# A change to a kernel

A Trainium2 kernel in raw Bass. Each change is traced through the code before it is run; then its result is given, and at the end why.

## The inputs

The reference program's inputs, by name, type and shape:

~~~text
x: float32 [512, 512]
src: int32 [8704]
dst: int32 [8704]
edge_type_4: int32 [8704]
edge_weight: float32 [8704]
L0_gnn_Wqkv: float32 [1536, 512]
L0_gnn_bqkv: float32 [1536]
L0_gnn_Wo: float32 [512, 512]
L0_gnn_bo: float32 [512]
L0_gnn_W1: float32 [512, 512]
L0_gnn_b1: float32 [512]
L0_gnn_g1: float32 [512]
L0_gnn_beta1: float32 [512]
L0_gnn_g2: float32 [512]
L0_gnn_beta2: float32 [512]
L1_gnn_W: float32 [512, 512]
L1_gnn_b: float32 [512]
L2_gnn_self_W: float32 [512, 512]
L2_gnn_self_b: float32 [512]
L2_gnn_rel_W: float32 [4, 512, 512]
L2_gnn_rel_b: float32 [4, 512]
L2_gnn_ln1_w: float32 [512]
L2_gnn_ln1_b: float32 [512]
L2_gnn_W1: float32 [512, 1024]
L2_gnn_b1: float32 [1024]
L2_gnn_W2: float32 [1024, 512]
L2_gnn_b2: float32 [512]
L2_gnn_ln2_w: float32 [512]
L2_gnn_ln2_b: float32 [512]
L3_gnn_Wq: float32 [512, 512]
L3_gnn_Wk: float32 [512, 512]
L3_gnn_Wv: float32 [512, 512]
L3_gnn_Wo: float32 [512, 512]
L3_gnn_ln1_g: float32 [512]
L3_gnn_ln1_b: float32 [512]
L3_gnn_ln2_g: float32 [512]
L3_gnn_ln2_b: float32 [512]
L3_gnn_W1: float32 [512, 256]
L3_gnn_b1: float32 [256]
L3_gnn_W2: float32 [256, 512]
L3_gnn_b2: float32 [512]
~~~

## The kernel

This version passes the check below. Parts that the changes do not touch are left out, as marked.

~~~python
from contextlib import ExitStack
import numpy as np
import concourse.bass as bass
from concourse import mybir
F32, F32R = mybir.dt.float32, mybir.dt.float32r
F16, BF16 = mybir.dt.float16, mybir.dt.bfloat16
I32, U32, I16 = mybir.dt.int32, mybir.dt.uint32, mybir.dt.int16
ALU = mybir.AluOpType
ACT = mybir.ActivationFunctionType
AX_X = mybir.AxisListType.X
P = 128
N = 512
D = 512
T = N // P
K = D // P
# ... lines 16 to 20 left out
HEADS = 8
HD = D // HEADS
ITEMS = HEADS * T
# ... lines 24 to 38 left out
WEIGHTS = ([("w0_q", K, D), ("w0_k", K, D), ("w0_v", K, D), ("w0_o", K, D), ("w0_1", K, D), ("w1", K, D), ("w2_self", K, D)]
# ... lines 40 to 42 left out
W = {name: n for n, (name, _, _) in enumerate(WEIGHTS)}
QUARTERS = [(n, k) for n, (name, ks, _) in enumerate(WEIGHTS) for k in range(ks) if name != "w0_k"]
def psum_plan():
    plan, used = {}, [0] * 8
    def use(name, bank):
        plan[name] = (bank, used[bank])
        used[bank] += 1
    def attention(a):
        for m in range(ITEMS):
            use(("score", a, m), m % 4)
            use(("probT", a, m), 4 + m % 3)
        for p in range(HEADS // 2):
            use(("mix", a, p), 7 if p < 3 else 3)
    def tiles(name, first, n=4):
        for i in range(n):
            use((name, i), first + i % 4)
    for s in range(2):
# ... lines 60 to 66 stand in the diff
    tiles("turn0", 4)
    tiles("countsT", 0)
    tiles("f0", 4)
    tiles("z1", 0)
    tiles("g1", 4)
    tiles("turn1", 0)
    for r in range(4):
        for i in range(4):
            use(("msg", r, i), 4 + i)
    tiles("self2", 0)
    tiles("agg2", 0)
    tiles("turn2", 4)
    tiles("hid2", 0, 8)
    tiles("f2", 4)
# ... lines 81 to 87 stand in the diff
    tiles("hid3", 0, 4)
    tiles("f3", 4)
    return plan
# ... lines 91 to 93 left out
BATCHES = ITEMS // 4
# ... lines 95 to 97 left out
W_LAST = {"w0_q": ("q0", 3), "w0_k": ("k0", 3), "w0_v": ("v0", 3), "w0_o": ("o0", 3), "w0_1": ("f0", 3), "w1": ("g1", 3),
          "w2_self": ("self2", 3), **{f"w2_rel{r}": ("msg", r, 3) for r in range(4)}, "w2_1a": ("hid2", 3), "w2_1b": ("hid2", 7), "w2_2a": ("f2", 3), "w2_2b": ("f2", 3),
          "w3_q": ("q3", 3), "w3_k": ("k3", 3), "w3_v": ("v3", 3), "w3_o": ("o3", 3), "w3_1": ("hid3", 3), "w3_2": ("f3", 3)}
def build(nc, x0, x0t, edges, edge_rows, edge_w, weights, rows_of, cols_of, rel_b, ident_d, iota_d, later_d, out):
# ... lines 102 to 104 left out
    with ExitStack() as ctx:
# ... lines 106 to 118 left out
        bank = [ctx.enter_context(nc.psum_tensor(f"bank{b}", [P, 512], F32)) for b in range(8)]
        ident = sb("ident", [P, P], F32)
        early = region([("iota", [P, 2 * N], F16)], [("call_b", [P, 2, N], I16)])
        iota = early["iota"]
        ident_r = sb("ident_r", [P, P], F32R)
# ... lines 124 to 160 left out
        second = sb("second", [P, 1], F32)
# ... lines 162 to 173 left out
        hidden, rows, whole, counts0, minus, offset = (ab[k] for k in ("hidden", "rows", "whole", "counts0", "minus", "offset"))
# ... lines 175 to 196 left out
        normed = [sem(f"normed{L}") for L in range(10)]
# ... lines 198 to 203 left out
        def wait_freed(eng, name):
            b, n = PLAN[name]
            eng.wait_ge(free[b], n + 1)
        def frees(ins, name):
            ins.then_inc(free[PLAN[name][0]], 1)
            return ins
        def ps(name):
            return bank[PLAN[name][0]]
        def chainer(eng, semaphore):
            count = [0]
            def link(ins):
                count[0] += 1
                ins.then_inc(semaphore, 1)
                eng.wait_ge(semaphore, count[0])
# ... lines 218 to 223 left out
        def _(sp_):
# ... lines 225 to 230 left out
            eng.dma_start(ident[:], ident_d).then_inc(s["ld_ident"], 16)
            eng.wait_ge(s["rows_clear"], 1)
            for n, name in enumerate(("b0_o", "b0_1", "b2_self", "b2_2")):
                eng.dma_start(rows[32 * n:32 * n + 2, :], rows_of[name].to_broadcast([2, D])).then_inc(s["ld_bias"], 16)
# ... lines 235 to 237 left out
            def raw(q):
                n, k = QUARTERS[q]
# ... lines 240 to 248 left out
            eng.dma_start(y[:], weights["w0_k"].rearrange("(k p) n -> p k n", p=P)).then_inc(s["ld_k"], 16)
# ... lines 250 to 256 left out
                eng.wait_ge(scattered[k], 16 * len(range(k, CHUNKS, WINDOW)))
            eng.dma_start(nbias[:], by_tile(bias_dram)).then_inc(s["bias_loaded"], 16)
# ... lines 259 to 265 stand in the diff
                    eng.wait_ge(s["res_ready"], T)
                    load_par(1, "b1")
                    eng.wait_ge(normed[0], T)
# ... lines 269 to 275 left out
                if q == QUARTERS.index((7, 0)):
# ... lines 277 to 279 left out
            for i in range(T):
                if i < T - 2:
                    eng.wait_ge(normed[9], i + 1)
# ... lines 283 to 287 left out
        def _(pool):
            link = chainer(pool, s["pool_chain"])
            def cast(n):
                name, ks, width = WEIGHTS[n]
                if n >= WSLOTS:
                    before = WEIGHTS[n - WSLOTS][0]
                    wait_full(pool, W_LAST[before])
                pool.dma_start(wh[n % WSLOTS][:, 0:ks, 0:width], weights[name].rearrange("(k p) d -> p k d", p=P)).then_inc(s[f"cast{n % 2}"], 16)
            def low(n, parts=None):
                _, ks, width = WEIGHTS[n]
                if n >= 3:
                    pool.wait_ge(s[f"cast{n % 2}"], 16 * (n // 2 - (0 if n % 2 else 1)))
                for k in range(ks) if parts is None else parts:
                    q = QUARTERS.index((n, k))
                    pool.wait_ge(s[f"ld_w{q % 3}"], 16 * (q // 3 + 1))
                    if n < 3:
                        pool.wait_ge(s["w_high"], q + 1)
                    pool.tensor_tensor(wl[n % WSLOTS][:, k, 0:width], wraw[:, q % 3, 0:width], wh[n % WSLOTS][:, k, 0:width],
                                       ALU.subtract).then_inc(s["w_low"], 1)
            pool.memset(minus[:], -18.0).then_inc(s["centre_set"], 1)
            pool.memset(offset[:], 4736.0).then_inc(s["centre_set"], 1)
# ... lines 309 to 315 stand in the diff
                    pool.wait_ge(s["inverse"], c + 1)
                    pool.tensor_scalar(sp[m % SP][:], sp[m % SP][:], scale[:, c:c + 1], 1.0 if mask is None else mask(i), ALU.mult, ALU.mult)\
# ... lines 318 to 323 stand in the diff
                    pool.tensor_tensor(y[:, i, :], x[:, i, :], par[:, slot, :], ALU.add).then_inc(s["res_ready"], 1)
            pool.wait_ge(s["hot_ready"], 2)
            pool.memset(nbias[:], -8.0 * MASK).then_inc(s["bias_init"], 1)
            pool.wait_ge(s["bias_init"], 1)
            for i in range(T):
                link(pool.affine_select(out=nbias[:, i, :], in_=nbias[:, i, :], pattern=[[-1, N]], compare_op=ALU.not_equal,
                                        fill=0.0, base=P * i, channel_multiplier=1))
            pool.dma_start(by_tile(bias_dram), nbias[:]).then_inc(s["bias_cleared"], 16)
            for f in range(K):
                pool.wait_ge(s["x_high"], f + 1)
                pool.wait_ge(s["hot_ready"], RING + 1 + f)
                pool.tensor_tensor(tl[:, f, :], y[:, f, :], th[:, f, :], ALU.subtract).then_inc(s["x_low"], 1)
            pool.wait_ge(s["bias_cleared"], 16)
            for c in range(CHUNKS):
                if c in LOWS_AT:
                    low(*LOWS_AT[c])
# ... lines 340 to 342 left out
                    pool.wait_ge(scattered[c % WINDOW], 16 * (c // WINDOW))
                pool.indirect_dma_start(out=bias_dram, out_offset=bass.IndirectOffsetOnAxis(ap=cell_at[:, c:c + 1], axis=0),
# ... lines 345 to 361 stand in the diff
            pool.wait_ge(normed[3], T)
            low(8)
            cast(9)
            low(9)
            cast(10)
            low(10)
            cast(11)
            low(11)
            cast(12)
            low(12)
            pool.wait_ge(s["bias3_ready"], T)
            pool.wait_ge(ld_par[4], 32)
            for i in range(T):
                pool.tensor_tensor(y[:, i, :], x[:, i, :], par[:, 4, :], ALU.add).then_inc(s["res_ready"], 1)
            cast(13)
            pool.wait_ge(normed[4], T)
            low(13)
            cast(14)
            low(14)
            cast(15)
            low(15)
            cast(16)
            cast(17)
            pool.wait_ge(normed[6], T)
            low(16)
            low(17)
# ... lines 388 to 396 stand in the diff
        def _(pe):
            def begin(name):
                b, n = PLAN[name]
                if n:
                    pe.wait_ge(free[b], n)
            def finish(mm, name):
                mm.then_inc(full[PLAN[name][0]], 1)
            def bias(name, n):
                begin(name)
                pe.matmul(ps(name)[:], masks[:, n, :], add2[:], start=True, stop=False)
            def half_columns(name, w, count, t, src, ln, late):
                w_ready(w)
                for part in range(2):
                    cut = slice(2 * P * part, 2 * P * (part + 1))
                    turned(t, 2 * part)(0)
                    turned(t, 2 * part + 1)(0)
                    for f in range(count):
                        if part == 0:
                            begin((name, f))
                        for k in range(K):
                            weight_h, weight_l = w_tile(w, f)(k)
# ... lines 418 to 421 left out
                        if part == 1:
                            finish(mm, (name, f))
                        elif f in late:
                            turn(t, src, ln, late[f])
            def product(name, left, right, ks=K, start=True, stop=True, ready=None):
                for k in range(ks):
                    if ready is not None:
                        ready(k)
                    (ah, al), (bh, bl) = left(k), right(k)
                    pe.matmul(ps(name)[:], al, bh, start=start and k == 0, stop=False)
                    pe.matmul(ps(name)[:], ah, bl, start=False, stop=False)
                    mm = pe.matmul(ps(name)[:], ah, bh, start=False, stop=stop and k == ks - 1)
                return mm
            def w_ready(n):
                pe.wait_ge(s["w_low"], QUARTERS.index((n, WEIGHTS[n][1] - 1)) + 1)
            def w_tile(n, c=None):
                def get(k):
                    cut = slice(0, WEIGHTS[n][2]) if c is None else slice(c * P, (c + 1) * P)
                    return wh[n % WSLOTS][:, k, cut], wl[n % WSLOTS][:, k, cut]
                return get
            def t_tile(i=None):
                cut = slice(0, N) if i is None else slice(i * P, (i + 1) * P)
                return lambda k: (th[:, k, cut], tl[:, k, cut])
            def chunk(c, total_c, sweep, slot, names, last):
                pe.wait_ge(s["hot_ready"], total_c)
                for n, name in enumerate(names):
# ... lines 448 to 450 left out
                    if last:
                        finish(mm, name)
                if not last:
                    mm.then_inc(s[f"hot_used{sweep}"], 1)
            def sweep(w, blocks, before, names):
                for name in names:
                    begin(name)
# ... lines 458 to 467 left out
                else:
# ... lines 469 to 471 left out
                    for n, name in enumerate(names):
                        i, kind = n % T, n // T
                        for slot in range(RING - 2, RING):
                            mm = pe.matmul(ps(name)[:], hot[:, slot, 0, i * P:(i + 1) * P], hot[:, slot, 1 + kind, :],
# ... lines 476 to 487 stand in the diff
                    ready(i)
                    begin((name, i))
                    finish(product((name, i), t_tile(i), w_tile(w), ks), (name, i))
            def row_tile(name, i, w, add, ready):
                bias((name, i), add)
                finish(product((name, i), t_tile(i), w_tile(w), K, start=False, ready=ready), (name, i))
            def turn(t, src, ln, i):
                pe.wait_ge(normed[ln], i + 1)
                begin((f"turn{t}", i))
                for f in range(K):
                    mm = pe.transpose(ps((f"turn{t}", i))[:, f * P:(f + 1) * P], src[:, i, f * P:(f + 1) * P], ident[:])
                finish(mm, (f"turn{t}", i))
            def turned(t, i):
# ... lines 501 to 507 stand in the diff
                        if q >= ITEMS // 2:
                            break
                        if q % T == 0:
                            pe.wait_ge(s["q_ready"], first + q // T + 1)
                            pe.wait_ge(s["k_ready"], first + q // T + 1)
                        for part, (left, right) in enumerate(((ql, kh), (qh, kl), (qh, kh))):
                            for m in (2 * q, 2 * q + 1):
                                p, i, e, hd = item(m)
                                rows_ = slice(HD * e, HD * e + HD)
                                if part == 0:
                                    begin(("score", a, m))
                                mm = pe.matmul(ps(("score", a, m))[:], left[rows_, p, i * P:(i + 1) * P], right[rows_, p, :],
                                               start=part == 0, stop=part == 2)
                                if part == 2:
                                    finish(mm, ("score", a, m))
                    for t in range(4 * b - 4, 4 * b):
                        if 0 <= t < ITEMS:
                            pe.wait_ge(s["scaled"], base + t + 1)
                            begin(("probT", a, t))
# ... lines 527 to 532 stand in the diff
                        if j == 0:
                            for t in range(PAIR * p + PAIR - 3, PAIR * p + PAIR):
                                wait_freed(pe, ("probT", a, t))
                            if p == 0:
                                pe.wait_ge(s["v_ready"], v_done)
                            begin(name)
                        for e in range(2):
                            hd = 2 * p + e
                            mm = pe.matmul(ps(name)[HD * e:HD * e + HD, :], v[:, j, hd * HD:(hd + 1) * HD],
                                           probT[:, hd % 4, j, :], start=j == 0, stop=j == T - 1, skip_group_check=True)
                        if j == T - 1:
                            finish(mm, name)
            pe.wait_ge(s["centre_set"], 3)
            before = 0
            for c in range(2):
# ... lines 548 to 557 stand in the diff
            for i in range(T):
                row_tile("o0", i, 3, 0, mixed(0, i))
                if i >= 2:
                    turn(0, h, 0, i - 2)
            for i in range(T):
                begin(("countsT", i))
                pe.wait_ge(s["cpl_ready"], T)
                for j in range(T):
                    target, cut = ps(("countsT", i))[:, j * P:(j + 1) * P], slice(i * P, (i + 1) * P)
                    pe.matmul(target, cpl[:, j, cut], ident_r[:], start=True, stop=False)
                    mm = pe.matmul(target, cph[:, j, cut], ident_r[:], start=False, stop=True)
                finish(mm, ("countsT", i))
            w_ready(4)
# ... lines 571 to 576 left out
            def by_source(names, rowh, rowl, high, low, count, ready):
                for k in range(T):
                    ready(k)
                    for f in range(K):
                        if k == 0:
                            begin(names[f])
                        cut = slice(f * P, (f + 1) * P)
                        pe.matmul(ps(names[f])[:], rowl[:, k, cut], high[:, k, :], start=k == 0, stop=False)
                        pe.matmul(ps(names[f])[:], rowh[:, k, cut], low[:, k, :], start=False, stop=False)
                        mm = pe.matmul(ps(names[f])[:], rowh[:, k, cut], high[:, k, :], start=False, stop=k == T - 1)
                        if k == T - 1:
                            finish(mm, names[f])
            by_source([("z1", f) for f in range(K)], rowh1, rowl1, cph, cpl, 0,
                      lambda k: (pe.wait_ge(s["cpl_ready"], k + 1), pe.wait_ge(s["rowl_ready"], k + 1)))
            w_ready(5)
            for i in range(T):
                begin(("g1", i))
                finish(product(("g1", i), t_tile(i), w_tile(5), ready=(lambda k: wait_freed(pe, ("z1", k))) if i == 0 else None), ("g1", i))
# ... lines 595 to 633 left out
            w_ready(12)
            for f in range(4):
                name = ("hid2", 4 + f)
                begin(name)
                finish(product(name, w_tile(12, f), t_tile()), name)
            def first_half(i):
                name, cut = ("f2", i), slice(i * P, (i + 1) * P)
                bias(name, 3)
                product(name, lambda k: (hidh[:, k, cut], hidl[:, k, cut]), w_tile(13), K, start=False, stop=False,
                        ready=(lambda k: pe.wait_ge(s["hidl_ready"], k + 1)) if i == 0 else None)
            def second_half(i):
                name, cut = ("f2", i), slice(i * P, (i + 1) * P)
                finish(product(name, lambda k: (hidh[:, 4 + k, cut], hidl[:, 4 + k, cut]), w_tile(14), K, start=False,
                               ready=(lambda k: pe.wait_ge(s["hidl_ready"], 4 + k + 1)) if i == 0 else None), name)
            w_ready(13)
            first_half(0)
            first_half(1)
            w_ready(14)
# ... lines 652 to 659 left out
            w_ready(15)
            for i in range(T):
# ... lines 662 to 664 left out
                begin(("v3", i))
                turned(3, i)(0)
                finish(product(("v3", i), t_tile(i), w_tile(15), ready=third_turn if i == 2 else None), ("v3", i))
# ... lines 668 to 675 stand in the diff
                finish(product(("o3", i), t_tile(i), w_tile(18), ready=mixed(3, i)), ("o3", i))
                if i >= 2:
                    turn(4, h, 7, i - 2)
            w_ready(19)
            for part in range(2):
                cut = slice(2 * P * part, 2 * P * (part + 1))
                turned(4, 2 * part)(0)
                turned(4, 2 * part + 1)(0)
                for f in range(2):
                    name = ("hid3", 2 * part + f)
                    begin(name)
                    for k in range(K):
                        weight_h, weight_l = w_tile(19, f)(k)
# ... lines 689 to 692 left out
                    finish(mm, name)
                    if part == 0:
                        turn(4, h, 7, 2 + f)
            w_ready(20)
            pe.wait_ge(s["add2_ready"], 4)
            for i in range(T):
                name, cut = ("f3", i), slice(i * P, (i + 1) * P)
                bias(name, 0)
                finish(product(name, lambda k: (hidh[:, k, cut], hidl[:, k, cut]), w_tile(20), 2, start=False,
                               ready=(lambda k: pe.wait_ge(s["hidl_ready"], 8 + i + k + 1)) if i % 2 == 0 else None), name)
        @block.scalar
        def _(act):
            link = chainer(act, s["act_chain"])
            def load_par(slot, name):
                act.dma_start(par[:, slot, :], rows_of[name].to_broadcast([P, D])).then_inc(ld_par[slot], 16)
            def high(name, dst, semaphore):
                wait_full(act, name)
                act.copy(dst, ps(name)[:]).then_inc(semaphore, 1)
# ... lines 711 to 715 left out
            def deviation(L, i, t):
                c = 4 * L + i
                act.wait_ge(summed[L], i + 1)
                link(act.activation(waste[L > 3][:], t, ACT.Square, bias=neg[:, c:c + 1], accum_out=square[:, c:c + 1]))
                act.activation(std[:, c:c + 1], square[:, c:c + 1], ACT.Sqrt, bias=const[:, 0:1], scale=1 / D).then_inc(dev[L], 1)
            def normalise(L, i):
                c = 4 * L + i
# ... lines 723 to 729 stand in the diff
                    act.activation(sp[m % SP][:], sp[m % SP][:], ACT.Exp, bias=peak[:, c:c + 1], scale=-1.0,
                                   accum_out=total[:, c:c + 1]).then_inc(s["exped"], 1)
                def even_row(t):
                    p, i, e, hd = item(t)
                    if hd >= 4:
                        wait_full(act, ("mix", a, p - 2))
                    wait_full(act, ("probT", a, t))
                    frees(act.copy(probT[:, hd % 4, :, i * P:(i + 1) * P],
                                   ps(("probT", a, t))[:].rearrange("p (j n) -> p j n", j=T)), ("probT", a, t))
                for b in range(BATCHES + 1):
                    if b >= 5 and b % 2:
                        mixed(a, (b - 5) // 2)
                    if b < BATCHES:
                        exponent(4 * b)
                    if b:
                        even_row(4 * b - 4)
                    if b < BATCHES:
                        exponent(4 * b + 1)
                    if b:
                        even_row(4 * b - 2)
# ... lines 750 to 755 stand in the diff
                high(("mix", a, p), th[:, p, :], s["th_ready"])
            act.wait_ge(s["row_keys"], 1)
# ... lines 758 to 762 left out
            for k in range(4):
                cut = slice(k * E // 4, (k + 1) * E // 4)
                act.dma_start(keyb[:, cut], keys_dram[:, cut].to_broadcast([P, E // 4])).then_inc(ld_keys[k], 16)
            def weight_high(q):
                n, k = QUARTERS[q]
# ... lines 768 to 778 left out
            def nearest(source, slot, to):
                link(act.activation(whole[:, slot, :], source, ACT.Identity, bias=const[:, 1:2], scale=1 / BASE))
                act.activation(to, whole[:, slot, :], ACT.Identity, bias=const[:, 2:3]).then_inc(s["hi_ready"], 1)
            for i in range(T):
                wait_full(act, ("counts", 0, i))
                frees(act.copy(packed[:, i, :], ps(("counts", 0, i))[:]), ("counts", 0, i))
# ... lines 785 to 789 left out
            act.wait_ge(s["unpacked"], 8)
            for b in range(8):
                wait_full(act, ("counts", 1, b))
                if b >= 4:
                    act.wait_ge(s["unpacked"], 8 + b - 3)
                nearest(ps(("counts", 1, b))[:], b % 2, packed[:, b % 4, :])
            for f in range(K):
# ... lines 797 to 807 stand in the diff
                act.copy(cph[:, i, :], call_of[i // 2][:, i % 2, :]).then_inc(s["cph_ready"], 1)
            deviation(0, 0, h[:, 0, :])
# ... lines 810 to 814 left out
            for i in range(T):
                wait_full(act, ("countsT", i))
                frees(act.activation(nbias[:, i, :], ps(("countsT", i))[:], ACT.Identity, accum_out=deg[:, 1, i:i + 1]), ("countsT", i))
            for i in range(T):
                wait_freed(act, ("countsT", i))
                act.sem_inc(s["counts_back"], 1)
# ... lines 821 to 884 left out
            for f in range(8):
# ... lines 886 to 888 left out
                frees(act.activation(hidden[:, f % 4, :], ps(("hid2", f))[:], ACT.Gelu, bias=cols[:, 8 + f:9 + f]), ("hid2", f))
# ... lines 890 to 906 left out
            act.wait_ge(s["res_ready"], 2 * T)
            act.dma_start(par[0:2, 4, :], rows_of["b3_2"].to_broadcast([2, D])).then_inc(s["ld_bias"], 16)
# ... lines 909 to 917 stand in the diff
            turned(4, 0)
            deviation(7, 2, h[:, 2, :])
            turned(4, 1)
            deviation(7, 3, h[:, 3, :])
            def half_hidden(part, f):
                name, cut = ("hid3", 2 * part + f), slice(2 * P * part, 2 * P * (part + 1))
                wait_full(act, name)
                frees(act.activation(hidden[:, f, cut], ps(name)[:, 0:2 * P], ACT.Relu, bias=cols[:, 16 + f:17 + f]), name)
# ... lines 926 to 941 left out
        def _(dve):
            link = chainer(dve, s["dve_chain"])
            def low(name, dst, highs, count):
                dve.wait_ge(highs, count)
                frees(dve.tensor_tensor(dst[0], ps(name)[:] if dst[2] is None else dst[2](ps(name)[:]), dst[1], ALU.subtract), name)
            def turned(t, i):
                cut = slice(i * P, (i + 1) * P)
                low((f"turn{t}", i), (tl[:, :, cut], th[:, :, cut], lambda a: a.rearrange("p (f n) -> p f n", f=K)),
                    s["th_ready"], (4, 12, 16, 20, 28)[t] + i + 1)
            def sum_done(L, i):
                c = 4 * L + i
                dve.tensor_scalar(neg[:, c:c + 1], total_z[:, c:c + 1], -1 / D, None, ALU.mult).then_inc(summed[L], 1)
# ... lines 954 to 965 left out
            def affine(L, i, gain, add):
                nm, r = reciprocal_of(L, i)
                link(dve.scalar_tensor_tensor(out=h[:, i, :], in0=h[:, i, :], scalar=nm, in1=par[:, gain, :], op0=ALU.add, op1=ALU.mult))
                dve.scalar_tensor_tensor(out=h[:, i, :], in0=h[:, i, :], scalar=r, in1=par[:, add, :], op0=ALU.mult, op1=ALU.add)\
                    .then_inc(normed[L], 1)
# ... lines 971 to 977 left out
            def shift_of(L, i):
                c = 4 * L + i
                nm, r = reciprocal_of(L, i)
                dve.tensor_tensor(shift[:, c:c + 1], nm, r, ALU.mult).then_inc(shifted[L], 1)
            def standard(L, i):
                nm, r = reciprocal_of(L, i)
                dve.tensor_scalar(x[:, i, :], h[:, i, :], nm, r, ALU.add, ALU.mult).then_inc(normed[L], 1)
            dve.wait_ge(s["ld_edge"], 16)
            link(dve.tensor_copy(ef[:], ei[:]))
            src, dst, typ = ef[:, 0, :], ef[:, 1, :], ef[:, 2, :]
# ... lines 988 to 1001 left out
            def settle(c, group, half):
                dve.wait_ge(s["dups"], group * 2 + (half + 1))
                at = c + 2 * half
                dve.scalar_tensor_tensor(out=cell_at[:, bass.ds(at, 2)], in0=dup[:, bass.ds(at, 2)], scalar=OUT_OF_RANGE,
                                         in1=key[:, bass.ds(at, 2)], op0=ALU.mult, op1=ALU.add).then_inc(s["placed"], 1)
            def build_chunk(j, slot):
                dve.tensor_scalar(hot[:, slot, 0, :], iota[:, 0:N], ef[:, 0, bass.ds(j, 1)], None, ALU.is_equal)
                dve.tensor_scalar(hot[:, slot, 1:3, :].rearrange("p a n -> p (a n)"), iota[:], pair_dst[:, bass.ds(j, 1)],
                                  digit[:, bass.ds(j, 1)], ALU.is_equal, ALU.mult).then_inc(s["hot_ready"], 1)
# ... lines 1011 to 1027 left out
            dve.sem_inc(s["const_ready"], 1)
# ... lines 1029 to 1034 left out
            def bias_rows(raw, rows_, count):
                dve.tensor_copy(add2[rows_, :], raw).then_inc(s["add2_ready"], 1)
                dve.wait_ge(s["add2_ready"], count + 1)
                dve.scalar_tensor_tensor(out=add2[rows_, :], in0=add2[rows_, :].bitcast(F32), scalar=second[rows_, :], in1=raw, op0=ALU.mult,
                                         op1=ALU.add).then_inc(s["add2_ready"], 1)
            def build_masks():
                link(dve.tensor_scalar(masks[:].rearrange("p a n -> p (a n)"), iota[:, 0:4 * P], 0.0, None, ALU.mult))
                for n in range(4):
                    rows_ = slice(32 * n, 32 * n + 2)
                    dve.tensor_scalar(masks[rows_, n, :], iota[rows_, 0:P], 0.0, 1.0, ALU.mult, ALU.add).then_inc(s["masks_ready"], 1)
# ... lines 1045 to 1065 left out
            def rest_of(pair, tile, count):
                dve.wait_ge(s["hi_ready"], count)
                dve.scalar_tensor_tensor(out=counts0[:, pair, 0, tile, :], in0=counts0[:, pair, 1, tile, :], scalar=-BASE,
                                         in1=packed[:, 4 * pair:4 * pair + 4, :][:, tile, :], op0=ALU.mult, op1=ALU.add)\
                    .then_inc(s["unpacked"], 1)
# ... lines 1071 to 1079 left out
            def new_rest(b):
                name = ("counts", 1, b)
                dve.wait_ge(s["hi_ready"], 8 + b + 1)
                frees(dve.scalar_tensor_tensor(out=packed[:, 4 + b % 4, :], in0=packed[:, b % 4, :], scalar=-BASE, in1=ps(name)[:], op0=ALU.mult, op1=ALU.add), name)
            def both_sums(b):
                pair, i = b // 4, b % 4
                dve.scalar_tensor_tensor(out=counts[:, pair, 1, i, :], in0=packed[:, b % 4, :], scalar=2 * MIDDLE, in1=counts0[:, pair, 1, i, :],
                                         op0=ALU.add, op1=ALU.add)
                wait_freed(dve, ("counts", 1, b))
                dve.scalar_tensor_tensor(out=counts[:, pair, 0, i, :], in0=packed[:, 4 + b % 4, :], scalar=2 * MIDDLE, in1=counts0[:, pair, 0, i, :],
                                         op0=ALU.add, op1=ALU.add).then_inc(s["unpacked"], 1)
# ... lines 1091 to 1094 left out
            new_rest(0)
            mark_two(second_left, 1)
            dve.sem_inc(s["dups_done"], 1)
            new_rest(1)
            both_sums(0)
            new_rest(2)
            both_sums(1)
            new_rest(3)
            both_sums(2)
            both_sums(3)
# ... lines 1105 to 1130 stand in the diff
                link(dve.tensor_tensor(to[:], to[:], counts[:, 1, 0, both, :], ALU.add))
                link(dve.tensor_tensor(to[:], to[:], counts[:, 1, 1, both, :], ALU.add))
# ... lines 1133 to 1152 stand in the diff
                    wait_full(dve, name)
                    if m >= SP:
                        wait_full(dve, ("probT", a, m - SP))
                    frees(dve.tensor_tensor_reduce(sp[m % SP][:], ps(name)[:], nbias[:, item(m)[1], :], -HD ** -0.5, 3e38, ALU.add, ALU.min,
                                                   peak[:, c:c + 1]), name)
                def inverse_of(t):
                    c = base + t
                    dve.wait_ge(s["exped"], c + 1)
                    dve.reciprocal(scale[:, c:c + 1], total[:, c:c + 1]).then_inc(s["inverse"], 1)
                def odd_row(t):
                    p, i, e, hd = item(t)
                    if hd >= 4:
                        wait_full(dve, ("mix", a, p - 2))
                    wait_full(dve, ("probT", a, t))
# ... lines 1167 to 1173 stand in the diff
                        if b >= 5 and b % 2:
                            mixed(a, (b - 5) // 2)
                        peak_of(4 * b + 1)
                    if b:
                        odd_row(4 * b - 3)
                    if b < BATCHES:
                        inverse_of(4 * b)
                        peak_of(4 * b + 2)
                        inverse_of(4 * b + 1)
                    if b:
                        odd_row(4 * b - 1)
# ... lines 1185 to 1190 stand in the diff
                mixed(a, 3)
            def mixed(a, p):
                base = 0 if a == 0 else 24
                low(("mix", a, p), (tl[:, p, :], th[:, p, :], None), s["th_ready"], base + p + 1)
# ... lines 1195 to 1201 stand in the diff
            dve.wait_ge(ld_par[2], 16)
            dve.wait_ge(ld_par[3], 16)
# ... lines 1204 to 1225 left out
            def scaled_low(i):
                dve.wait_ge(s["rowh_ready"], i + 1)
                dve.scalar_tensor_tensor(out=rowl1[:, i, :], in0=x[:, i, :], scalar=deg[:, 3, i:i + 1], in1=rowh1[:, i, :],
                                         op0=ALU.mult, op1=ALU.subtract).then_inc(s["rowl_ready"], 1)
# ... lines 1230 to 1245 left out
            def message_add(r, i):
                name = ("msg", r, i)
                wait_full(dve, name)
                dve.tensor_tensor(ps(name)[:], ps(name)[:], rel_add[:, r, :], ALU.add).then_inc(s["msg_added"], 1)
            def message_low(r, i):
# ... lines 1251 to 1253 left out
                dve.sem_inc(s["msgl_ready"], 1)
# ... lines 1255 to 1302 left out
            def mask_and_log(i):
                dve.wait_ge(s["log_ready"], i + 1)
                dve.scalar_tensor_tensor(out=nbias[:, i, :], in0=y[:, i, :], scalar=8.0, in1=nbias[:, i, :], op0=ALU.mult,
                                         op1=ALU.add).then_inc(s["bias3_ready"], 1)
# ... lines 1307 to 1330 left out
            def hid_low(f, count):
                dve.wait_ge(s["hidh_ready"], count)
                dve.tensor_tensor(hidl[:, f, :], hidden[:, f % 4, :], hidh[:, f, :], ALU.subtract).then_inc(s["hidl_ready"], 1)
# ... lines 1334 to 1352 left out
            def value_rows(i):
                wait_full(dve, ("v3", i))
                frees(dve.tensor_copy(v[:, i, :], ps(("v3", i))[:]), ("v3", i))
                wait_freed(dve, ("v3", i))
                dve.sem_inc(s["v_ready"], 1)
# ... lines 1358 to 1362 left out
            dve.wait_ge(s["ld_bias"], 80)
            wait_full(dve, ("f2", T - 1))
# ... lines 1365 to 1373 stand in the diff
            centre(7, 1, ("o3", 1), x[:, 1, :])
            affine(7, 0, 2, 3)
# ... lines 1376 to 1382 left out
            def half_low(part, f):
                cut = slice(2 * P * part, 2 * P * (part + 1))
                dve.wait_ge(s["hidh_ready"], 8 + 2 * part + f + 1)
                dve.tensor_tensor(hidl[:, f, cut], hidden[:, f, cut], hidh[:, f, cut], ALU.subtract).then_inc(s["hidl_ready"], 1)
# ... lines 1387 to 1403 left out
            for i in (T - 2, T - 1):
                nm, r = reciprocal_of(9, i)
                dve.tensor_scalar(x[:, i, :], h[:, i, :], nm, r, ALU.add, ALU.mult).then_inc(s["end_normed"], 1)
# ... lines 1407 to 1455 left out
~~~

## The check

Each version is built for the chip and then run in the instruction-level simulator with its race detector on. The run must end, and the outputs must be finite and agree with the reference within bounds. A version can fail by a data race, a semaphore race, a deadlock, NaN or inf, wrong values, a read of memory that it has not written, or a refusal by the build. The simulator fills memory that was never written with NaN and refuses most reads of bytes that still belong to an earlier tile. The race detector takes semaphore waits and drains, with what follows from them, as order. Queue order serves between TensorE's matmuls and transposes, except in the row-tile case below; on another engine it does not order a compute instruction's write after an earlier compute instruction's read, whatever the distance. It also counts as data races, when nothing orders them, two engines on one PSUM bank and 32-partition quadrant, reads included; two matmuls from different row tiles of one tiling mode into one bank and quadrant; and two Pool instructions in which different Q7 cores both read or both write the same 16 partitions, the cores being counted from each operand's start partition. A wait on an engine's compute instruction covers its earlier compute instructions. Most reads of SBUF or PSUM bytes last written under another tensor's name are refused, padding included.

## Change 1, to the kernel above

~~~diff
--- before.py
+++ after.py
@@ -60,7 +60,8 @@
         for b in range(8):
             use(("counts", s, b), b)
     tiles("q0", 0)
-    tiles("k0", 4)
+    for f in range(K):
+        use(("k0", f), 7 if f else 4)
     tiles("v0", 0)
     attention(0)
     tiles("o0", 0)
@@ -81,7 +82,8 @@
     tiles("turn3", 0)
     tiles("v3", 4)
     tiles("q3", 0)
-    tiles("k3", 4)
+    for f in range(K):
+        use(("k3", f), 7 if f else 4)
     attention(3)
     tiles("o3", 0)
     tiles("turn4", 4)
@@ -259,7 +261,7 @@
             eng.wait_ge(s["bias_loaded"], 16)
             eng.dma_start(x[:], x0.rearrange("(i p) d -> p i d", p=P)).then_inc(s["ld_x"], 16)
             for q in range(8, len(QUARTERS)):
-                if q == QUARTERS.index((6, 3)):
+                if q == QUARTERS.index((5, 2)):
                     eng.wait_ge(s["cph_ready"], T)
                     eng.wait_ge(s["cpl_ready"], T)
                     load_par(4, "g0_2")
@@ -309,7 +311,7 @@
             pool.wait_ge(s["centre_set"], 2)
             pool.memset(offset[0:4, :], 4768.0).then_inc(s["centre_set"], 1)
             pool.memset(rows[:], 0.0).then_inc(s["rows_clear"], 1)
-            def scale_rows(a, base, mask, work):
+            def scale_rows(a, base, mask, work, asked):
                 for m in range(ITEMS):
                     p, i, e, hd = item(m)
                     c = base + m
@@ -318,6 +320,8 @@
                         .then_inc(s["scaled"], 1)
                     if m in work:
                         low(*work[m])
+                    if m in asked:
+                        cast(asked[m])
             def next_residual(a, slot):
                 wait_full(pool, ("score", a, ITEMS - 1))
                 for i in range(T):
@@ -345,17 +349,14 @@
                                         in_=ewn[:, c:c + 1], in_offset=None,
                                         bounds_check=CELLS - 1, oob_is_err=False).then_inc(scattered[c % WINDOW], 16)
             cast(3)
-            pool.wait_ge(s["call_summed"], 2)
-            low(3)
-            cast(4)
-            cast(5)
-            scale_rows(0, 0, None, {4 + 3 * j: (n, [f]) for j, (n, f) in enumerate((n, f) for n in (4, 5) for f in range(K))})
+            scale_rows(0, 0, None, {6 + 3 * j: (n, [f]) for j, (n, f) in enumerate((n, f) for n in (3, 4) for f in range(K))}, {11: 4, 14: 5})
             pool.wait_ge(s["ld_x"], 16)
             pool.wait_ge(ld_par[1], 16)
             next_residual(0, 1)
             cast(6)
+            pool.wait_ge(normed[2], T)
+            low(5)
             cast(7)
-            pool.wait_ge(normed[2], T)
             low(6)
             low(7)
             cast(8)
@@ -388,9 +389,8 @@
             cast(18)
             low(18)
             cast(19)
-            cast(20)
             scale_rows(3, ITEMS, lambda i: deg[:, 4, i:i + 1],
-                       {4 + 3 * j: (n, [f]) for j, (n, f) in enumerate([(19, 0), (19, 1), (19, 2), (19, 3), (20, 0), (20, 1)])})
+                       {4 + 3 * j: (n, [f]) for j, (n, f) in enumerate([(19, 0), (19, 1), (19, 2), (19, 3), (20, 0), (20, 1)])}, {11: 20})
             pool.wait_ge(ld_par[1], 48)
             next_residual(3, 1)
         @block.tensor
@@ -476,12 +476,14 @@
                                            start=False, stop=slot == RING - 1, skip_group_check=True)
                         finish(mm, name)
             def columns(name, w, ready, ks=K, n=K):
-                if w != W["w0_k"]:
-                    w_ready(w)
+                w_ready(w)
                 ready(0)
                 for f in range(n):
                     begin((name, f))
                     finish(product((name, f), w_tile(w, f), t_tile(), ks), (name, f))
+            def key_column(name, w, f):
+                begin((name, f))
+                finish(product((name, f), w_tile(w, f), t_tile()), (name, f))
             def rows(name, w, ready, ks=K):
                 w_ready(w)
                 for i in range(T):
@@ -501,7 +503,7 @@
                 return lambda k: wait_freed(pe, (f"turn{t}", i)) if k == 0 else None
             def mixed(a, i):
                 return lambda k: wait_freed(pe, ("mix", a, k)) if i == 0 else None
-            def attention(a, base):
+            def attention(a, base, keys, w):
                 first, v_done = 4 * (a // 3), 4 * (a // 3 + 1)
                 for b in range(BATCHES + 2):
                     for q in (2 * b, 2 * b + 1):
@@ -527,6 +529,8 @@
                             for j in range(T):
                                 mm = pe.transpose(ps(("probT", a, t))[:, j * P:(j + 1) * P], sp[t % SP][:, j * P:(j + 1) * P], ident[:])
                             finish(mm, ("probT", a, t))
+                    if b < K - 1:
+                        key_column(keys, w, b + 1)
                     quarters = [(p, j) for p in range(HEADS // 2) for j in range(T) if min(2 * p + 3 + j // 2, BATCHES + 1) == b]
                     for p, j in quarters:
                         name = ("mix", a, p)
@@ -548,10 +552,11 @@
                 sweep(1 + c, CBLOCKS[c], before, [("counts", c, b) for b in range(8)])
                 before += CBLOCKS[c] * RING
             columns("q0", 0, lambda i: pe.wait_ge(s["x_low"], K))
-            columns("k0", 1, lambda i: pe.wait_ge(s["k_low"], K))
+            pe.wait_ge(s["k_low"], K)
+            key_column("k0", 1, 0)
             rows("v0", 2, lambda i: None)
             pe.wait_ge(s["ld_ident"], 16)
-            attention(0, 0)
+            attention(0, 0, "k0", 1)
             pe.wait_ge(s["add2_ready"], 2)
             pe.wait_ge(s["masks_ready"], 4)
             w_ready(3)
@@ -668,8 +673,9 @@
                 if i == 0:
                     turn(3, x, 6, 2)
             columns("q3", 16, lambda i: None)
-            columns("k3", 17, lambda i: None)
-            attention(3, ITEMS)
+            w_ready(17)
+            key_column("k3", 17, 0)
+            attention(3, ITEMS, "k3", 17)
             w_ready(18)
             for i in range(T):
                 begin(("o3", i))
@@ -723,7 +729,7 @@
                 act.wait_ge(shifted[L], i + 1)
                 act.activation(x[:, i, :], h[:, i, :], ACT.Identity, bias=shift[:, c:c + 1], scale=rstd[:, c:c + 1]).then_inc(normed[L], 1)
                 act.wait_ge(normed[L], i + 1)
-            def attention(a, base):
+            def attention(a, base, key_high):
                 def exponent(m):
                     wait_freed(act, ("score", a, m))
                     c = base + m
@@ -750,6 +756,8 @@
                     if b < BATCHES:
                         exponent(4 * b + 2)
                         exponent(4 * b + 3)
+                    if b < K - 1:
+                        key_high(b + 1)
                 for p in range(2, HEADS // 2):
                     mixed(a, p)
             def mixed(a, p):
@@ -797,11 +805,13 @@
                 wait_full(act, ("q0", f))
                 act.activation(qh[:, f, :], ps(("q0", f))[:], ACT.Identity, bias=cols[:, f:f + 1]).then_inc(s["q_high"], 1)
             act.wait_ge(s["hi_ready"], 16)
-            act.wait_ge(s["add2_ready"], 2)
-            for f in range(K):
+            def first_key_high(f):
+                if f == 1:
+                    act.wait_ge(s["add2_ready"], 2)
                 wait_full(act, ("k0", f))
                 act.activation(kh[:, f, :], ps(("k0", f))[:], ACT.Identity, bias=cols[:, 4 + f:5 + f]).then_inc(s["k_high2"], 1)
-            attention(0, 0)
+            first_key_high(0)
+            attention(0, 0, first_key_high)
             roots_next()
             act.wait_ge(s["call_summed"], T)
             for i in range(T):
@@ -909,9 +919,10 @@
             turned(3, 3)
             for f in range(K):
                 high(("q3", f), qh[:, f, :], s["q_high"])
-            for f in range(K):
+            def key_high(f):
                 high(("k3", f), kh[:, f, :], s["k_high2"])
-            attention(3, ITEMS)
+            key_high(0)
+            attention(3, ITEMS, key_high)
             roots_next()
             deviation(7, 0, h[:, 0, :])
             deviation(7, 1, h[:, 1, :])
@@ -1105,26 +1116,6 @@
             for f in range(K):
                 dve.wait_ge(s["k_high"], f + 1)
                 dve.tensor_tensor(wl[1][:, f, :], y[:, f, :], wh[1][:, f, :], ALU.subtract).then_inc(s["k_low"], 1)
-            new_rest(4)
-            both_sums(4)
-            build_masks()
-            dve.wait_ge(s["ld_ident"], 16)
-            link(dve.tensor_reduce(second[:], ident[:, 1::32], AX_X, ALU.add))
-            link(dve.tensor_scalar(second[:], second[:], -1.0, None, ALU.mult))
-            new_rest(5)
-            both_sums(5)
-            dve.wait_ge(s["ld_bias"], 64)
-            bias_rows(rows[:], slice(0, P), 0)
-            for b in (6, 7):
-                new_rest(b)
-                both_sums(b)
-            link(dve.tensor_copy(ident_r[:], ident[:]))
-            def part_low(name, f, dst, top, add, highs, done):
-                dve.wait_ge(highs, f + 1 if name[-1] == "0" else K + f + 1)
-                frees(dve.scalar_tensor_tensor(out=dst[:, f, :], in0=ps((name, f))[:], scalar=add, in1=top[:, f, :], op0=ALU.add,
-                                               op1=ALU.subtract), (name, f))
-                wait_freed(dve, (name, f))
-                dve.sem_inc(done, 1)
             def call_sum(half):
                 both, to = slice(2 * half, 2 * half + 2), call_of[half]
                 link(dve.tensor_tensor(to[:], counts[:, 0, 0, both, :], counts[:, 0, 1, both, :], ALU.add))
@@ -1133,20 +1124,39 @@
                 for i in (2 * half, 2 * half + 1):
                     cut = slice(i * P, (i + 1) * P)
                     dve.tensor_tensor(to[:, i % 2, cut], to[:, i % 2, cut], ident[:], ALU.add).then_inc(s["call_summed"], 1)
-            dve.wait_ge(s["unpacked"], 16)
-            call_sum(1)
+            def part_low(name, f, dst, top, add, highs, done):
+                dve.wait_ge(highs, f + 1 if name[-1] == "0" else K + f + 1)
+                frees(dve.scalar_tensor_tensor(out=dst[:, f, :], in0=ps((name, f))[:], scalar=add, in1=top[:, f, :], op0=ALU.add,
+                                               op1=ALU.subtract), (name, f))
+                wait_freed(dve, (name, f))
+                dve.sem_inc(done, 1)
+            new_rest(4)
             dve.wait_ge(s["ld_cols"], 16)
             for f in range(K):
                 part_low("q0", f, ql, qh, cols[:, f:f + 1], s["q_high"], s["q_ready"])
-            for f in range(K):
+            def first_key_low(f):
                 part_low("k0", f, kl, kh, cols[:, 4 + f:5 + f], s["k_high2"], s["k_ready"])
+            both_sums(4)
+            new_rest(5)
+            both_sums(5)
+            first_key_low(0)
+            for b in (6, 7):
+                new_rest(b)
+                both_sums(b)
+            build_masks()
+            dve.wait_ge(s["ld_ident"], 16)
+            link(dve.tensor_reduce(second[:], ident[:, 1::32], AX_X, ALU.add))
+            link(dve.tensor_scalar(second[:], second[:], -1.0, None, ALU.mult))
+            link(dve.tensor_copy(ident_r[:], ident[:]))
+            dve.wait_ge(s["ld_bias"], 64)
+            bias_rows(rows[:], slice(0, P), 0)
             dve.wait_ge(ld_par[0], 16)
             for i in range(T):
                 wait_full(dve, ("v0", i))
                 frees(dve.tensor_tensor(v[:, i, :], ps(("v0", i))[:], par[:, 0, :], ALU.add), ("v0", i))
                 wait_freed(dve, ("v0", i))
                 dve.sem_inc(s["v_ready"], 1)
-            def attention(a, base):
+            def attention(a, base, key_low):
                 dve.wait_ge(s["bias_loaded" if a == 0 else "bias3_ready"], 16 if a == 0 else T)
                 def peak_of(m):
                     name, c = ("score", a, m), base + m
@@ -1167,7 +1177,7 @@
                     frees(dve.tensor_copy(probT[:, hd % 4, :, i * P:(i + 1) * P],
                                           ps(("probT", a, t))[:].rearrange("p (j n) -> p j n", j=T)), ("probT", a, t))
                 for b in range(BATCHES + 1):
-                    if b:
+                    if b >= K:
                         inverse_of(4 * b - 1)
                     if b < BATCHES:
                         peak_of(4 * b)
@@ -1185,6 +1195,9 @@
                     if b < BATCHES:
                         peak_of(4 * b + 3)
                         inverse_of(4 * b + 2)
+                    if b < K - 1:
+                        inverse_of(4 * b + 3)
+                        key_low(b + 1)
                 mixed(a, 2)
                 if a == 0:
                     call_sum(0)
@@ -1195,7 +1208,12 @@
             def call_low(i):
                 dve.wait_ge(s["cph_ready"], i + 1)
                 dve.tensor_tensor(cpl[:, i, :], call_of[i // 2][:, i % 2, :], cph[:, i, :], ALU.subtract).then_inc(s["cpl_ready"], 1)
-            attention(0, 0)
+            def first_keys_low(f):
+                if f == 2:
+                    dve.wait_ge(s["unpacked"], 16)
+                    call_sum(1)
+                first_key_low(f)
+            attention(0, 0, first_keys_low)
             call_low(0)
             call_low(1)
             dve.wait_ge(s["ld_x"], 16)
@@ -1365,9 +1383,10 @@
             bias_rows(par[0:2, 4, :], slice(0, 2), 2)
             for f in range(K):
                 part_low("q3", f, ql, qh, 0.0, s["q_high"], s["q_ready"])
-            for f in range(K):
+            def key_low(f):
                 part_low("k3", f, kl, kh, 0.0, s["k_high2"], s["k_ready"])
-            attention(3, ITEMS)
+            key_low(0)
+            attention(3, ITEMS, key_low)
             dve.wait_ge(ld_par[2], 48)
             dve.wait_ge(ld_par[3], 48)
             centre(7, 0, ("o3", 0), x[:, 0, :])
~~~

### Trace

1. The diff, in order.
- Plan: `k0` and `k3` move from banks 4..7 to bank 4 for f=0 and bank 7 for f=1..3.
- Sync: the par-load stop moves from quarter (6,3) to (5,2).
- Pool: `scale_rows` gains `asked` casts. The `call_summed` wait goes, and `low(3)` and `low(4)` spread over m=6..27. `cast(4)` is at 11, `cast(5)` at 14, `cast(20)` at 11. `low(5)` comes after `normed[2]`, before `cast(7)`.
- PE: `key_column` runs column 0 before attention and 1..3 at the ends of b=0..2.
- Act: `key_high(b+1)` at the ends of b=0..2. The `add2_ready` wait moves to f==1.
- DVE: q0 lows precede `both_sums(4)`, and k0 low 0 precedes `new_rest(6)`. Masks, `ident_r` and bias rows come later. `call_sum(1)` runs inside attention at f==2. `inverse_of(4b+3)` moves to the end of b=0..2.

2. Bank 7 by count: counts take n=0,1, k0 columns 1..3 take n=2,3,4, mix 0..2 take 5,6,7. PE issues column 1 at b=0, column 2 at b=1, column 3 at b=2. Mix 0 starts at `min(2*p + 3 + j // 2, ...)` = 3. Issue order equals plan order. Bank 4 is counts 0,1, k0 column 0 at n=2, then probT 0. Banks 5 and 6 give probT n=2, waiting for `new_rest(5)` and `new_rest(6)`, both before attention. In layer 3, v3 comes before k3 in banks 4 and 7 in both plan and code. Closed by `pe.wait_ge(free[b], n)`.

3. Can the interleaved columns deadlock? At PE b=0, scores 0..3 need `k_ready` 1, given by column 0, and banks freed from v0. Column 1 needs `free[7]` >= 2, from `new_rest(7)`. At Act b=0, exponents 0..3 run, then `key_high(1)`. DVE b=0 runs peaks 0..3 and inverses 0..3, then `key_low(1)`, raising `free[7]` to 3.
PE b=1: scores 4..7, probT 0..3 needing `scaled` 4, then column 2 needing `free[7]` >= 3. Inverse 3 was issued at DVE b=0, so Pool can scale item 3 and `odd_row(3)` is reachable. Had inverse 3 stayed at the head of b=1 it would still be there; either way no cycle. PE b=2: q=4 waits `k_ready` 2, already given at DVE b=0; q=8 at b=4 wants 3, q=12 at b=6 wants 4. Mix 0 at b=3 wants `free[7]` >= 5, given by `key_low(3)` at DVE b=2. No wait points forward.

4. Are all inverses issued once? b=0,1,2 give 4b..4b+3, so 0..11. b=3 gives 12,13,14. `if b >= K` gives 15 at b=4, on to 31 at b=8. None missing or doubled.

5. Do late columns read live operands? `key_column` reads `th`, `tl` and weight slot 1 (17 % 3 = 2 in layer 3 if WSLOTS is 3; the constant is left out). The first overwrite of `th`/`tl` is `mixed(a, 0)` at b=5. It waits for mix 0, which is issued on PE after column 3. A matmul completes in program order by the Trainium skill's TensorE page, so that wait covers the read. The weight slot is overwritten by `cast(4)` after `wait_full(pool, W_LAST[before])`, the final k0 column when WSLOTS is 3. Pool waits there after scaling item 11, while column 3 needs only `scaled` 8. No cycle; the same holds for `cast(20)` and k3.

6. Pool semaphores. `low(3,[0])` at m=6 waits `cast1` >= 16, before `cast(5)` exists. At m=14 `cast(5)` is issued on `cast1`; at m=15 `low(3,[3])` waits `cast1` >= 16 again. Could a mixture of increments meet it? The Trainium skill's DMA page warns that two DMAs in flight on one semaphore can fill each other's count. Here `cast(3)` was fully observed by the same engine at m=6, so value 16 already stood before `cast(5)` was issued. The later wait proves nothing new and needs nothing new. `low(5)` waits 32 (`cast(3)`, `cast(5)`) before `cast(7)` is issued. `low(4)` from m=18 waits `cast0` 16, `cast(4)` having been issued at 11 and `cast(6)` not until after the loop. Keys 6..27 all lie under ITEMS=32.

7. The removed `call_summed` wait: does `low(3,[0])` at m=6 hit bytes `call_sum(1)` needs? It can run before that sum, since inverse 6 precedes it on DVE. With three slots it writes `wl[0]`, whose old reader q0 is covered by `cast(3)`'s wait. That slot already held weight 0 while counts were built, so `counts` does not share it.

8. Sync stop. Quarter numbers: n=3 is 8..11, n=4 is 12..15, n=5 starts at 16, so (5,2) is 18. Low parts 3 and 4 need only 8..15, loaded before the stop. The stop waits `cph_ready`, `cpl_ready`, `res_ready` and `normed[0]`. These need attention, the Pool residual and o0 with w3, all available with 16 lows done. `low(5)` needs 18 and 19 and waits `normed[2]`. z1 consumes the rows made after f0, and g1 is the first user of weight 5, behind `w_ready(5)`, after z1. Leaving the stop at 23 would have put par loads behind raw slots released only by `low(5)`; 18 avoids it. Lines 269 to 275 are left out.

9. DVE reordering. `new_rest(5)` rewrites `packed[:, 5]` after `both_sums(1)` read it. It waits `hi_ready` 14, and Act's b=5 waited `unpacked` >= 10, so this is ordered. DVE blocking on q0 before `both_sums(4)` cannot stop Act: b=7 needs `unpacked` 12, reached by `both_sums(3)`. PE v0 then gets banks 0..3 from the q0 lows. `build_masks` still reads `iota` before `call_sum(1)` writes its aliased call buffer, and later `link` waits on DVE cover those reads. `call_sum(1)` waits `unpacked` 16 for its operands.

10. Act writes `kh[:, 0, :]` without `add2_ready`; `kh[:, 1..3]` keep it. Does column 0 share bytes with `rows`? Likewise `ql` and `kl[:, 0]` now come before the last `both_sums`. The region layout for these is left out, so the printed lines show no overlap. The split at `if f == 1` keeps the guard for the later columns only; this is residual risk.

11. Bank conflicts: column 1 in bank 7 is read by Act, then by DVE behind `k_high2`, and PE re-enters through `free[7]`. Score, probT and column banks are disjoint. `ident_r`, masks and `add2` are ready before o0 and countsT through `masks_ready`, `add2_ready` and `cpl_ready`.

12. Weighing: no printed line yields a cycle, a bank conflict or a missing value. The riskiest new access is the late k0 column in bank 7 with `th`/`tl`, closed by `begin` on `free[7]` and by mix-0 completion before `mixed(a, 0)`. What remains is the unseen overlay of `kh`/`ql`/`kl` and the repeated `cast1` wait. The forecast is a pass.

Verdict before the run: it passes the check (chance of passing: 75 in 100).

### Result

The version passed the check. It also gave the right result on a Trainium2 chip.

## Why change 1 passed

A near version failed with a semaphore race:

~~~text
SemaphoreRace: Pool (I-635) waits for semaphore $128 cast1 >= 16, which can be met by Pool (I-617) (incremented it to 16) and also by Pool (I-619) (incremented it to 32): on hardware the wait may pass after either.
~~~

From that version to this one:

~~~diff
--- before.py
+++ after.py
@@ -262,5 +262,5 @@
             eng.dma_start(x[:], x0.rearrange("(i p) d -> p i d", p=P)).then_inc(s["ld_x"], 16)
             for q in range(8, len(QUARTERS)):
-                if q == QUARTERS.index((6, 3)):
+                if q == QUARTERS.index((5, 2)):
                     eng.wait_ge(s["cph_ready"], T)
                     eng.wait_ge(s["cpl_ready"], T)
@@ -321,6 +321,6 @@
                     if m in work:
                         low(*work[m])
-                    if m == 11:
-                        cast(asked)
+                    if m in asked:
+                        cast(asked[m])
             def next_residual(a, slot):
                 wait_full(pool, ("score", a, ITEMS - 1))
@@ -350,13 +350,12 @@
                                         bounds_check=CELLS - 1, oob_is_err=False).then_inc(scattered[c % WINDOW], 16)
             cast(3)
-            cast(5)
-            scale_rows(0, 0, None, {6 + 3 * j: (n, [f]) for j, (n, f) in enumerate((n, f) for n in (3, 4) for f in range(K))}, 4)
+            scale_rows(0, 0, None, {6 + 3 * j: (n, [f]) for j, (n, f) in enumerate((n, f) for n in (3, 4) for f in range(K))}, {11: 4, 14: 5})
             pool.wait_ge(s["ld_x"], 16)
             pool.wait_ge(ld_par[1], 16)
             next_residual(0, 1)
             cast(6)
-            cast(7)
             pool.wait_ge(normed[2], T)
             low(5)
+            cast(7)
             low(6)
             low(7)
@@ -392,5 +391,5 @@
             cast(19)
             scale_rows(3, ITEMS, lambda i: deg[:, 4, i:i + 1],
-                       {4 + 3 * j: (n, [f]) for j, (n, f) in enumerate([(19, 0), (19, 1), (19, 2), (19, 3), (20, 0), (20, 1)])}, 20)
+                       {4 + 3 * j: (n, [f]) for j, (n, f) in enumerate([(19, 0), (19, 1), (19, 2), (19, 3), (20, 0), (20, 1)])}, {11: 20})
             pool.wait_ge(ld_par[1], 48)
             next_residual(3, 1)
~~~

`cast(3)` and `cast(5)` both increment `cast1`, since `n % 2` is 1 for each. `low(3)` waits for 16, and `low(5)` for 32.

The near version issued both casts before any `low(3)` wait. Its message says the wait `cast1 >= 16` can be met by I-617, which increments to 16, or by I-619, which increments to 32. In the printed code the first two increments of `cast1` are `cast(3)` and `cast(5)`, and only `low(3)` waits for 16 on it, so I-635 is a wait of `low(3)`. The deciding rule comes from that message and the Trainium skill's DMA page: two DMAs in flight on one semaphore can fill each other's count, so 16 would not prove that `cast(3)` landed.

Here `{11: 4, 14: 5}` issues `cast(5)` after item 14. The parts of `low(3)` at items 6, 9 and 12 have already waited for 16 with only `cast(3)` issued on `cast1`. The repeated wait at item 15 asks for nothing new.

The same order keeps `low(5)` clean: it waits for 32 before `cast(7)` is issued, where the near version issued `cast(7)` first. On `cast0`, `cast(4)` is issued at item 11 and `low(4)` ends at item 27, before `cast(6)`. The kernel before the change had the same protection: full `low(3)` came before `cast(5)`.

The trace in hindsight. The forecast was right. One sentence of step 11 is false as written: it calls the score, `probT` and column banks disjoint, but column 0 and `probT` share bank 4, where `begin` on `free[4]` orders them; only columns 1 to 3, in bank 7, are apart from both. Step 6 decided it: it found `cast(3)` alone at the first wait, `cast(5)` at item 14, the repeated wait at item 15, and 32 observed before `cast(7)`. Recounted, `16 * (n // 2 - (0 if n % 2 else 1))` gives 16, 16 and 32 for n = 3, 4 and 5. Steps 2 and 3 also hold: bank 7 reaches the first mix at use 5.

The pass settles for this version the doubt about the repeated wait and the `kh`/`ql`/`kl` overlay left open in steps 10 and 12. Step 5 rested on an unprinted WSLOTS, step 7 on a guess about `wl[0]`, step 8 partly on unprinted load lines, and step 10 on the unprinted region layout.

To carry over. When weight casts by DMA are moved and alternate between two semaphores, list for each wait every increment already issued on its semaphore. The increment of the next DMA on that semaphore must be ordered after the wait for the lower count, or after the increments which that wait counted.
